# A change to a kernel

A Trainium2 kernel in raw Bass. Each change is traced through the code before it is run; then its result is given, and at the end why.

## The inputs

The reference program's inputs, by name, type and shape:

~~~text
x: float32 [16, 128, 1024]
ctx_4096: float32 [16, 128, 1024]
L0_xattn_Wq: float32 [512, 128]
L0_xattn_Wk: float32 [512, 128]
L0_xattn_Wv: float32 [512, 128]
L0_xattn_Wo: float32 [128, 512]
L0_xattn_bo: float32 [128]
L0_xattn_g: float32 [1, 128, 1]
L0_ffn_qweight: int32 [512, 1024]
L0_ffn_scales: float32 [1024, 1]
L0_ffn_zeros: float32 [1024, 1]
L0_ffn_bias: float32 [1024]
~~~

## The kernel

This version passes the check below. Parts that the changes do not touch are left out, as marked.

~~~python
from contextlib import ExitStack
import numpy as np
import concourse.bass as bass
from concourse import mybir
F32 = mybir.dt.float32
F32R = mybir.dt.float32r
F16 = mybir.dt.float16
BF16 = mybir.dt.bfloat16
I32 = mybir.dt.int32
ALU = mybir.AluOpType
ACT = mybir.ActivationFunctionType
AX_X = mybir.AxisListType.X
P = 128
BANK = 512
STEPS = 8
# ... lines 16 to 23 left out
TURNED = 2
PAIRS = STEPS // 2
ROUND = 1.5 * 2.0 ** 23
def build(nc, x, ctx_in, wq, wk, wv, wo, bo, g, qweight, scales, zeros, bias, out):
    NB, DIM, N = x.shape
    HID = wq.shape[0]
    DH = 64
    HEADS = HID // DH
    HC = HID // P
    TC = N // P
    HALVES = N // BANK
    OUT = qweight.shape[1]
    RC = qweight.shape[0] // P
# ... lines 37 to 39 left out
    with ExitStack() as ctx:
        def sb(name, shape, dt=F32):
            return ctx.enter_context(nc.sbuf_tensor(name, shape, dt))
        def psum(name, shape):
            return ctx.enter_context(nc.psum_tensor(name, shape, F32))
        def sem(name):
            return ctx.enter_context(nc.semaphore(name))
        ident = sb("ident", [P, P])
        ones = sb("ones", [P, 1])
        v_abs = sb("v_abs", [P, 1])
        v_top = sb("v_top", [P, 1])
# ... lines 51 to 59 left out
        wk_hi = sb("wk_hi", [P, HID], F32R)
        wk_lo = sb("wk_lo", [P, HID], F32R)
# ... lines 62 to 73 left out
        c_hi = sb("c_hi", [P, N], F32R)
# ... lines 75 to 95 left out
        q_exp = sb("q_exp", [P, QR, HID])
# ... lines 97 to 100 left out
        k_exp = sb("k_exp", [P, 2, N])
        k_nmax = sb("k_nmax", [P, HC])
# ... lines 103 to 111 left out
        q_tok_hi = [sb(f"q_tok_hi{r}", [P, 2 * HID], F16) for r in range(2)]
        q_tok_lo = [sb(f"q_tok_lo{r}", [P, 2 * HID], F16) for r in range(2)]
        q_hi = sb("q_hi", [P, STEPS, HC, P], F16)
        q_lo = sb("q_lo", [P, STEPS, HC, P], F16)
        m_t = sb("m_t", [P, HID])
        g_parts = sb("g_parts", [P, 2, HC, P], F16)
# ... lines 118 to 120 left out
        n2 = sb("n2", [P, TC])
        rn = sb("rn", [P, TC])
# ... lines 123 to 136 left out
        ffn_rows = sb("ffn_rows", [P, OUT], BF16)
        x2n_hi, x2n_lo = (spare[:].bitcast(F16)[:, h * N:(h + 1) * N] for h in range(2))
        rs2_part = sb("rs2_part", [P, 2])
        x2_parts = sb("x2_parts", [P, 2, TC, P], F16)
# ... lines 141 to 149 stand in the diff
        k_flat = q_exp[:].rearrange("p t h -> p (t h)")
        wq_in = k_flat[:, 0:HID].rearrange("p (k c) -> p k c", k=HC)
        wk_in = k_flat[:, HID:2 * HID].rearrange("p (k c) -> p k c", k=HC)
        wv_in = k_flat[:, 2 * HID:3 * HID].rearrange("p (k c) -> p k c", k=HC)
        wo_in = k_flat[:, 3 * HID:4 * HID]
        wo_t = k_flat[:, 4 * HID:5 * HID].rearrange("p (k o) -> p k o", k=HC)
        ps_q = psum("ps_q", [P, BANK])
        ps_k = psum("ps_k", [P, HALVES * BANK])
# ... lines 158 to 164 stand in the diff
        rows_loaded = sem("rows_loaded")
        qw_loaded = sem("qw_loaded")
# ... lines 167 to 175 left out
        vo_ready = sem("vo_ready")
# ... lines 177 to 182 left out
        w_converted = sem("w_converted")
# ... lines 184 to 197 left out
        qmax_done = sem("qmax_done")
        qsub_done = sem("qsub_done")
# ... lines 200 to 208 left out
        kexp_done = sem("kexp_done")
        tk_ready = sem("tk_ready")
        tk_moved = sem("tk_moved")
# ... lines 212 to 226 left out
        vabs_ready = sem("vabs_ready")
        vtop_done = sem("vtop_done")
        cabs_done = sem("cabs_done")
        cabs_ready = sem("cabs_ready")
        ctop_done = sem("ctop_done")
# ... lines 232 to 262 left out
        y_ready = sem("y_ready")
        ymul_done = sem("ymul_done")
# ... lines 265 to 270 stand in the diff
            return q_packed[m] if high else q_low[m]
        FIRST, LAST = -1, NB + 2
        TK = 2 * (HC - TURNED)
# ... lines 274 to 278 left out
        def halves(ap):
            return [ap[:, h * BANK:(h + 1) * BANK] for h in range(HALVES)]
# ... lines 281 to 284 left out
        def _(sp):
            def load_x(b, s):
                sp.dma_start(x_in[s][:], x[b]).then_inc(x_loaded[s], 16)
            def load_c(b, s):
                sp.dma_start(c_in[s][:], ctx_in[b]).then_inc(c_loaded[s], 16)
            load_x(0, 0)
            sp.dma_start(wq_in, wq.rearrange("(k p) c -> p k c", p=P)).then_inc(wqk_loaded, 16)
            sp.dma_start(wk_in, wk.rearrange("(k p) c -> p k c", p=P)).then_inc(wqk_loaded, 16)
            load_c(0, 0)
            sp.dma_start(wo_in, wo).then_inc(wo_loaded, 16)
            for dst, src in (
                (wv_in, wv.rearrange("(k p) c -> p k c", p=P)),
                (bo_col[:], bo.rearrange("(p a) -> p a", a=1)),
                (gs_col[:], g.rearrange("a p b -> (a p) b")),
            ):
                sp.dma_start(dst, src).then_inc(wvo_loaded, 16)
            for k, src in enumerate((scales.rearrange("(t p) a -> t (p a)", p=P),
                                     zeros.rearrange("(t p) a -> t (p a)", p=P),
                                     bias.rearrange("(t p) -> t p", p=P))):
                sp.dma_start(rows_in[:, k, :], src).then_inc(rows_loaded, 16)
            for m in range(RC):
                sp.dma_start(q_packed[m], qweight[m * P:(m + 1) * P, :]).then_inc(qw_loaded, 16)
            load_x(1, 1)
            load_c(1, 1)
            sp.dma_start(scale_bc[:], scales.rearrange("o a -> (a o)").partition_broadcast(P)).then_inc(scale_spread, 16)
            sp.wait_ge(consts_made, 11)
            def place_rows(part):
                sp.wait_ge(rows_split, (1, 3, 4)[part])
                for r in range(4):
                    row = 32 * part + r
                    sp.dma_start(ffn_rows[row:row + 1, :].rearrange("a (t c) -> a t c", t=TC),
                                 row_parts[:, r // 3, part, :]).then_inc(rows_placed, 16)
            def turn_q(b, p, name):
                tok, turned, done, turned_sem = ((q_tok_hi, q_hi, qhi_done, qhi_turned) if name == "hi" else
                                                 (q_tok_lo, q_lo, qlo_done, qlo_turned))
# ... lines 320 to 327 stand in the diff
                tok, turned, done, turned_sem = ((k_hi, k_t_hi, khi_done, khi_turned) if name == "hi" else
                                                 (k_lo, k_t_lo, klo_done, klo_turned))
                sp.wait_ge(done, TURNED * b + j + 1)
                if b > 0:
                    sp.wait_ge(m_ready, b)
                sp.dma_start_transpose(turned[:, :, j * P:(j + 1) * P], tok[j][:]).then_inc(turned_sem, 16)
            def iteration(i, s, do_a, do_c, do_f):
                a, c, f = i, i - 1, i - 2
                if i == NB:
                    turn_q(END, 3, "hi")
                    turn_q(END, 3, "lo")
                    for turned, tok, done, turned_sem in ((x2_hi, x2n_hi, x2hi_done, x2hi_turned),
                                                          (x2_lo, x2n_lo, x2lo_done, x2lo_turned)):
                        sp.wait_ge(done, END)
                        sp.wait_ge(y_ready, 2 * f)
                        sp.dma_start_transpose(turned[:], tok[:]).then_inc(turned_sem, 16)
                    sp.wait_ge(y_done, 2 * f)
                    sp.dma_start(out[f - 1], y[:]).then_inc(y_stored, 16)
                    sp.wait_ge(y_done, 2 * END)
                    sp.dma_start(out[f], y[:]).then_inc(y_stored, 16)
                    return
                if i == NB + 1:
                    for part, cols in enumerate((slice(0, BANK), slice(BANK, BANK + 256), slice(BANK + 256, N))):
                        sp.wait_ge(y_done, 2 * END + part + 1)
                        sp.dma_start(out[END][:, cols], y_last[:, cols]).then_inc(y_stored, 16)
# ... lines 353 to 355 left out
                if do_f:
                    sp.wait_ge(x2hi_done, f + 1)
                    if f == 0:
                        sp.wait_ge(w_converted, 2 * RC)
                    else:
                        sp.wait_ge(y_ready, 2 * f)
                    sp.dma_start_transpose(x2_hi, x2n_hi).then_inc(x2hi_turned, 16)
                if do_a:
                    turn_k(a, 0, "lo")
                if do_f:
                    sp.wait_ge(x2lo_done, f + 1)
                    sp.dma_start_transpose(x2_lo, x2n_lo).then_inc(x2lo_turned, 16)
# ... lines 368 to 385 left out
                if do_f and i != END:
                    sp.wait_ge(y_done, 2 * (f + 1))
                    sp.dma_start(out[f], y[:]).then_inc(y_stored, 16)
# ... lines 389 to 393 left out
            sp.wait_ge(y_stored, 16 * (NB + 2))
        @block.gpsimd
        def _(pool):
            nc.gpsimd.memset(ident[:], 0.0).then_inc(consts_made, 1)
# ... lines 398 to 409 left out
            def iteration(i, s, do_n, do_a, do_c, do_f):
# ... lines 411 to 441 left out
                def low_k(b, j):
                    pool.wait_ge(khi_done, TURNED * b + j + 1)
                    if begun(b):
                        pool.wait_ge(klo_turned, 16 * TURNED * b)
                    nc.gpsimd.tensor_tensor(k_lo[j][:], k_exp[:, j, :], k_hi[j][:], ALU.subtract).then_inc(klo_done, 1)
# ... lines 447 to 452 left out
                def add_x2(h):
                    pool.wait_ge(att_done, 2 * c + h + 1)
                    if h == 0:
                        pool.wait_ge(xres_loaded, 16 * (c + 1))
                        if i == 1:
                            pool.wait_ge(w_converted, 2 * RC)
                        else:
                            pool.wait_ge(x2n_done, c)
                    nc.gpsimd.tensor_tensor(halves(x2)[h], halves(og)[h], halves(x_res)[h], ALU.add).then_inc(x2_done, 1)
# ... lines 462 to 471 left out
                def add_y(h):
                    pool.wait_ge(ymul_done, 2 * f + h + 1)
                    nc.gpsimd.tensor_tensor(halves(y)[h], halves(y)[h], halves(x2)[h], ALU.add).then_inc(y_done, 1)
# ... lines 475 to 484 left out
                if i == NB:
# ... lines 486 to 488 left out
                    nc.gpsimd.tensor_tensor(halves(y)[1], halves(y)[1], halves(x2)[1], ALU.add).then_inc(y_done, 1)
# ... lines 490 to 542 left out
        def _(act):
            def set_up():
                act.wait_ge(wt_ready, 1)
                nc.scalar.activation(wk_hi[:], ps_ta[:], ACT.Copy).then_inc(whi_done, 1)
            def move_vo():
                act.wait_ge(vo_ready, 1)
                for q in range(2):
                    nc.scalar.activation(vo[:].rearrange("p (k q o) -> p q k o", q=2, o=P)[:, q],
                                         ps_o[q][:].rearrange("p (k o) -> p k o", k=HC), ACT.Copy).then_inc(vo_moved, 1)
            def convert_nibble(m, high):
                act.wait_ge(nibble_done, 2 * m + high + 1)
                nc.scalar.activation(w_int[:, high, m], nibble_of(m, high), ACT.Copy).then_inc(w_converted, 1)
            def iteration(i, s, do_n, do_a, do_c, do_f):
                n, a, c, f = i + 1, i, i - 1, i - 2
                def exp_k(b, sums, j):
                    act.wait_ge(kmax_done, 4 * b + j + 1)
                    bias = k_nmax[:, j:j + 1]
                    if j < TURNED:
                        if begun(b):
                            act.wait_ge(kexp_done, 4 * (b - 1) + j + 1)
                        nc.scalar.activation(k_bias[:, j:j + 1], bias, ACT.Identity,
                                             bias=k_lift[:]).then_inc(kbias_done, 1)
                        act.wait_ge(kbias_done, TURNED * b + j + 1)
                        bias = k_bias[:, j:j + 1]
                    held, of = (j - 2, b) if j >= 2 else (j + 2, b - 1)
                    if of >= 0:
                        if held < TURNED:
# ... lines 570 to 576 stand in the diff
                    if begun(b):
                        act.wait_ge(khi_turned, 16 * TURNED * b)
                        act.wait_ge(klo_done, TURNED * (b - 1) + j + 1)
                    nc.scalar.activation(k_hi[j][:], k_exp[:, j, :], ACT.Copy).then_inc(khi_done, 1)
                def high_c():
                    act.wait_ge(c_loaded[1 - s], loads(n, 1 - s))
                    if begun(8 * n):
                        act.wait_ge(k_ready, 8 * n)
                    nc.scalar.activation(c_hi[:], c_in[1 - s][:], ACT.Copy).then_inc(chi_done, 1)
                def move_rs():
                    act.wait_ge(rs_ready, f + 1)
                    if begun(2 * f):
                        act.wait_ge(y_ready, 2 * f)
                    nc.scalar.activation(rs_t[:], ps_o[1][:, 0:P], ACT.Copy).then_inc(rs_moved, 1)
                def part_rows(part):
                    if part == 0:
                        act.wait_ge(zero_steps, 5)
                    act.wait_ge(rows_split, 2 * part)
                    nc.scalar.activation(row_parts[:, :, part, :], rows_in[:, 1:3, :], ACT.Copy).then_inc(rows_split, 1)
                def load_ahead():
                    if i == 1:
                        act.wait_ge(rows_placed, 16 * 12)
                    if do_c:
                        if begun(c):
# ... lines 601 to 623 left out
                def exp_q(j):
                    act.wait_ge(qsub_done, 8 * a + j + 1)
                    nc.scalar.activation(q_exp[:, j, :], q_exp[:, j, :], ACT.Exp, scale=w_unit[:]).then_inc(qexp_done, 1)
# ... lines 627 to 636 left out
                def move_tk(k):
                    t0, fc = 4 * (k % 2), k // 2
                    act.wait_ge(tk_ready, TK * a + k + 1)
                    if k == 0 and begun(a):
                        act.wait_ge(m_ready, a)
                    nc.scalar.activation(k_t[:, t0:t0 + 4, fc * P:(fc + 1) * P],
                                         (ps_ta, ps_tb)[k % 2][:].rearrange("p (t c) -> p t c", t=4),
                                         ACT.Copy).then_inc(tk_moved, 1)
# ... lines 645 to 654 left out
                def move_m(b):
                    act.wait_ge(m_ready, b + 1)
                    if begun(b):
                        act.wait_ge(g_ready, b)
                    if b == 0:
                        act.wait_ge(gfit_steps, 4)
                        act.wait_ge(rows_split, 4)
                    nc.scalar.activation(m_t[:], ps_m[:], ACT.Identity, scale=g_fit[:]).then_inc(m_moved, 1)
                def square(h):
                    if i == 1 and h == 0:
                        act.wait_ge(bogs_done, 1)
                        act.wait_ge(w_converted, 4)
# ... lines 667 to 681 left out
                def split_rs(b, total):
# ... lines 683 to 685 left out
                    nc.scalar.activation(rs_parts[:, 0:3, 0], total[:].to_broadcast([P, 3]), ACT.Copy).then_inc(rs_steps, 1)
# ... lines 687 to 693 left out
                    nc.scalar.activation(rs_parts[:, 0:3, 2], rs_parts[:, 0:3, 1], ACT.Identity, bias=rs_rest[:],
# ... lines 695 to 697 left out
                def high_x2():
                    act.wait_ge(rstd2_steps, 4 * (f + 1))
                    if f == 0:
                        act.wait_ge(w_converted, 2 * RC)
                    if begun(f):
                        act.wait_ge(x2hi_turned, 16 * f)
                        act.wait_ge(x2lo_done, f)
                    nc.scalar.activation(x2n_hi.rearrange("p (t r) -> p t r", t=2), turned_x2(), ACT.Identity,
                                         bias=nmr2[:], scale=rstd2[:]).then_inc(x2hi_done, 1)
                def normalise_x2():
                    if begun(f):
                        act.wait_ge(rs_steps, 4 * f)
                    nc.scalar.activation(x2n, turned_x2(), ACT.Identity, bias=nmr2[:], scale=rstd2[:],
                                         accum_out=rs2[:]).then_inc(x2n_done, 1)
                if i == FIRST:
                    high_x()
                    high_c()
# ... lines 715 to 717 left out
                    nc.scalar.activation(wo_t, ps_tb[:].rearrange("p (k o) -> p k o", k=HC),
                                         ACT.Copy).then_inc(wot_moved, 1)
                    act.wait_ge(wfit_steps, 3)
                    nc.scalar.activation(wq_hi[:], ps_q[:], ACT.Identity, scale=w_fit[:]).then_inc(whi_done, 1)
# ... lines 722 to 730 stand in the diff
                    high_q(END, 3)
                    act.wait_ge(x2_done, 2 * c)
# ... lines 733 to 742 left out
                    nc.scalar.activation(rs_t[:], ps_ta[:, 0:P], ACT.Copy).then_inc(rs_moved, 1)
                    return
                if i == NB + 1:
                    act.wait_ge(rstd2_steps, 4 * NB)
                    for h in range(HALVES):
                        nc.scalar.activation(x2n[:, h, :], x2_last[:].rearrange("p (r t) -> p t r", t=2)[:, h, :],
                                             ACT.Identity, bias=nmr2[:], scale=rstd2[:],
                                             accum_out=rs2_part[:, h:h + 1]).then_inc(x2n_done, 1)
                    act.wait_ge(y_ready, 2 * f)
                    for h in range(HALVES):
                        act.wait_ge(tx_ready, h + 1)
                        nc.scalar.activation(x2_hi[:, 4 * h:4 * h + 4, :],
                                             ps_o[h][:].rearrange("p (t c) -> p t c", t=4),
                                             ACT.Copy).then_inc(txhi_done, 1)
                    act.wait_ge(x2n_done, NB + 1)
                    nc.scalar.activation(rs2[:], rs2_part[:, 0:1], ACT.Identity,
                                         bias=rs2_part[:, 1:2]).then_inc(rs2_added, 1)
                    act.wait_ge(rs2_added, 1)
                    split_rs(f, rs2)
                    act.wait_ge(rs_ready, f + 1)
# ... lines 763 to 795 stand in the diff
                    high_x()
                    move_m(a)
                    norm_x()
                    load_ahead()
                    exp_k(n, 1 - s, 0)
                    high_k(n, 0)
                    move_tc(0)
                    exp_k(n, 1 - s, 1)
                    move_tc(1)
                    return
                if i > 1:
                    move_m(c)
# ... lines 808 to 810 left out
                exp_q(0)
                high_k(a, 1)
                exp_k(a, s, 2)
                high_q(c, 2)
# ... lines 815 to 820 stand in the diff
                exp_k(a, s, 3)
                if do_f:
                    move_rs()
# ... lines 824 to 835 stand in the diff
                load_ahead()
                high_q(a, 1)
                exp_q(6)
                if do_n:
# ... lines 840 to 842 left out
                    exp_k(n, 1 - s, 0)
                    high_k(n, 0)
                exp_q(7)
                if do_n:
                    move_tc(1)
                if do_n:
                    exp_k(n, 1 - s, 1)
# ... lines 850 to 853 left out
        def _(dve):
            def low_wk():
                dve.wait_ge(whi_done, 1)
                nc.vector.tensor_tensor(wk_lo[:], ps_ta[:], wk_hi[:].bitcast(F32), ALU.subtract).then_inc(wlo_done, 1)
# ... lines 858 to 861 left out
            def set_up_rows():
                dve.wait_ge(rows_loaded, 48)
                scale, zero = rows_in[:, 0, :], rows_in[:, 1, :]
                nc.vector.reciprocal(inv_scale, scale).then_inc(zero_steps, 1)
                dve.wait_ge(zero_steps, 1)
                nc.vector.tensor_tensor(zero, zero, inv_scale, ALU.mult).then_inc(zero_steps, 1)
                dve.wait_ge(zero_steps, 2)
                nc.vector.tensor_scalar(zero, zero, ROUND, None, ALU.add).then_inc(zero_steps, 1)
                dve.wait_ge(zero_steps, 3)
                nc.vector.tensor_scalar(zero, zero, ROUND, -1.0, ALU.subtract, ALU.mult).then_inc(zero_steps, 1)
                row_bias = rows_in[:, 2, :]
                nc.vector.tensor_tensor(row_bias, row_bias, inv_scale, ALU.mult).then_inc(zero_steps, 1)
                nc.vector.tensor_copy(ident16[:], ident[:]).then_inc(ident16_done, 1)
            def set_up_gains():
                dve.wait_ge(vo_moved, 2)
                nc.vector.tensor_reduce(v_abs[:], vo[:], op=ALU.max, axis=AX_X,
# ... lines 878 to 884 stand in the diff
                dve.wait_ge(gfit_steps, 1)
                nc.vector.reciprocal(g_fit[:], g_unit[:]).then_inc(gfit_steps, 1)
                nc.vector.tensor_scalar(g_back[:], g_unit[:], q_scale / Q_RANGE, None, ALU.mult).then_inc(gfit_steps, 1)
                dve.wait_ge(gfit_steps, 3)
                dve.wait_ge(gs_done, 1)
                nc.vector.tensor_scalar(gs_back[:], g_back[:], gs_col[:], None, ALU.mult).then_inc(gfit_steps, 1)
# ... lines 891 to 896 stand in the diff
                nc.vector.tensor_scalar(nibble_of(m, 1), q_packed[m], 4, 15, ALU.logical_shift_right,
                                        ALU.bitwise_and).then_inc(nibble_done, 1)
            def iteration(i, s, do_n, do_a, do_c, do_f):
                n, a, c, f = i + 1, i, i - 1, i - 2
                def max_k(b, j):
                    dve.wait_ge(k_ready, 8 * b + 2 * j + 2)
                    if begun(4 * (b - 1) + j + 1):
# ... lines 904 to 916 stand in the diff
                    if begun(4 * (a - 1) + j // 2 + 1):
                        dve.wait_ge(qlo_done, 4 * (a - 1) + j // 2 + 1)
                    nc.vector.tensor_tensor(q_exp[:, j, :].rearrange("p (h d) -> p h d", h=HEADS), heads,
                                            q_nmax[:, j, :].unsqueeze(2).to_broadcast([P, HEADS, DH]),
                                            ALU.add).then_inc(qsub_done, 1)
                def sum_q(b, p):
                    two = slice(2 * p, 2 * p + 2)
                    dve.wait_ge(qexp_done, 8 * b + 2 * p + 2)
                    nc.vector.tensor_reduce(q_sum[:, two, :], q_exp[:, two, :].rearrange("p t (h d) -> p t h d", h=HEADS),
                                            op=ALU.add, axis=AX_X).then_inc(qsum_done, 1)
                    dve.wait_ge(qsum_done, 4 * b + p + 1)
                    nc.vector.reciprocal(q_rec[:, two, :], q_sum[:, two, :]).then_inc(qrec_done, 1)
                def scale_last_q():
# ... lines 930 to 936 left out
                    nc.vector.tensor_tensor(pair, pair, rec.unsqueeze(2).to_broadcast([P, 2 * HEADS, DH]),
                                            ALU.mult).then_inc(qs_done, 1)
                def fit_c():
                    dve.wait_ge(ctop_done, n + 1)
                    if begun(n):
# ... lines 942 to 954 left out
                def floor_n2():
# ... lines 956 to 958 left out
                    nc.vector.tensor_scalar(n2[:], ps_o[0][:, 0:TC], NORM_FLOOR_SQ, None, ALU.max).then_inc(n2_moved, 1)
                def stats_x2(source):
                    if begun(4 * c):
                        dve.wait_ge(rstd2_steps, 4 * c)
                    for h in range(HALVES):
                        dve.wait_ge(x2_done, 2 * c + h + 1)
                        nc.vector.bn_stats(stats2[:, h, :], halves(source)[h]).then_inc(stats2_part, 1)
                    dve.wait_ge(stats2_part, 2 * (c + 1))
                    nc.vector.bn_aggr(mv2[:], stats2[:].rearrange("p a b -> p (a b)")).then_inc(stats2_done, 1)
                def invert_k():
                    dve.wait_ge(kexp_done, 4 * (a + 1))
# ... lines 970 to 997 left out
                def attend(b, h):
                    dve.wait_ge(rb_ready, 2 * b + h + 1)
                    dve.wait_ge(og_done, 2 * b + h + 1)
                    nc.vector.tensor_tensor(halves(og)[h], halves(og)[h], ps_o[h][:], ALU.mult).then_inc(att_done, 1)
                def add_x(b, h, x2_of):
# ... lines 1003 to 1006 left out
                    nc.vector.tensor_tensor(halves(x2_of)[h], halves(og)[h], halves(x_res)[h], ALU.add).then_inc(x2_done, 1)
                def write_y(b, h, y_of, x2_of):
# ... lines 1009 to 1014 left out
                    nc.vector.tensor_tensor(halves(y_of)[h], halves(y_of)[h], halves(x2_of)[h], ALU.add).then_inc(y_done, 1)
# ... lines 1016 to 1027 left out
                def stats_x():
# ... lines 1029 to 1032 left out
                    for h in range(HALVES):
                        nc.vector.bn_stats(stats1[:, h, :], halves(x_in[1 - s])[h]).then_inc(stats1_part, 1)
# ... lines 1035 to 1037 left out
                def top_c():
                    dve.wait_ge(cabs_ready, n + 1)
                    nc.vector.tensor_reduce(c_top[:], ps_o[1][:, 0:P], op=ALU.max, axis=AX_X).then_inc(ctop_done, 1)
                if i == FIRST:
# ... lines 1042 to 1049 left out
                    nc.vector.tensor_reduce(w_top[:], ps_m[:, 0:P], op=ALU.max, axis=AX_X).then_inc(wfit_steps, 1)
# ... lines 1051 to 1061 left out
                if i == NB:
                    dve.wait_ge(y_ready, 2 * f)
                    nc.vector.tensor_tensor(halves(y)[1], ps_q[:], halves(scale_bc)[1], ALU.mult).then_inc(ymul_done, 1)
                    low_x2(f)
                    for h in range(HALVES):
                        dve.wait_ge(n2_ready, NB + h)
                        nc.vector.tensor_scalar(n2[:, 4 * h:4 * h + 4], halves(ps_k)[h][:, 4 * h:4 * h + 4], NORM_FLOOR_SQ,
                                                None, ALU.max).then_inc(n2_moved, 1)
                    dve.wait_ge(rstd2_steps, 4 * c)
                    for h in range(HALVES):
# ... lines 1072 to 1074 left out
                        nc.vector.bn_stats(stats2[:, h, :], halves(x2_last)[h]).then_inc(stats2_part, 1)
# ... lines 1076 to 1079 left out
                if i == NB + 1:
                    for h in range(HALVES):
                        dve.wait_ge(txhi_done, h + 1)
                        nc.vector.tensor_tensor(x2_lo[:, 4 * h:4 * h + 4, :],
                                                ps_o[h][:].rearrange("p (t c) -> p t c", t=4),
# ... lines 1085 to 1087 left out
                    for quarter in range(2):
                        cols = slice(BANK + quarter * 256, BANK + quarter * 256 + 256)
                        dve.wait_ge(y_ready, 2 * f + quarter + 2)
                        nc.vector.tensor_tensor(y_last[:, cols], (ps_q, ps_k)[quarter][:, 0:256], scale_bc[:, cols],
                                                ALU.mult).then_inc(ymul_done, 1)
                        dve.wait_ge(ymul_done, 2 * f + quarter + 2)
                        nc.vector.tensor_tensor(y_last[:, cols], y_last[:, cols], x2_last[:, cols],
                                                ALU.add).then_inc(y_done, 1)
# ... lines 1096 to 1117 stand in the diff
                    sum_q(a, 1)
                    shift_q(6)
                    stats_x()
                    mean_x()
                    shift_q(7)
# ... lines 1123 to 1125 left out
                    max_k(n, 0)
                    split_g(a)
                    sum_q(a, 2)
                    max_k(n, 1)
                    low_tc(n, 1 - s, 0)
                    sum_q(a, 3)
                    return
# ... lines 1133 to 1143 stand in the diff
                shift_q(3)
                if do_f:
# ... lines 1146 to 1150 left out
                shift_q(4)
                invert_k()
                sum_q(a, 1)
                if do_f and i != END:
                    scale_y(1)
                shift_q(5)
# ... lines 1157 to 1159 left out
                shift_q(6)
# ... lines 1161 to 1163 left out
                if i == END:
                    shift_q(7)
                    sum_q(a, 2)
                    sum_q(a, 3)
# ... lines 1168 to 1177 left out
                sum_q(a, 2)
                max_k(n, 0)
                low_tc(n, 1 - s, 0)
                if do_c:
                    for h in range(HALVES):
                        attend(c, h)
                shift_q(7)
                if do_c:
                    stats_x2(x2)
                max_k(n, 1)
                sum_q(a, 3)
            pipeline(iteration)
        @block.tensor
        def _(pe):
            pe.wait_ge(consts_made, 11)
            pe.wait_ge(wqk_loaded, 32)
            for w, ps in ((wk_in, ps_ta), (wq_in, ps_q)):
                for k in range(HC):
                    last = nc.tensor.transpose(ps[:, k * P:(k + 1) * P], w[:, k, :], ident[:])
                last.then_inc(wt_ready, 1)
            pe.wait_ge(wo_loaded, 16)
            for k in range(HC):
                last = nc.tensor.transpose(ps_tb[:, k * P:(k + 1) * P], wo_in[:, k * P:(k + 1) * P], ident[:])
            last.then_inc(wt_ready, 1)
            def set_up_vo():
# ... lines 1203 to 1208 stand in the diff
                                            wo_t[rows, h // 2, :], start=True, stop=True)
# ... lines 1210 to 1216 stand in the diff
                    nc.tensor.matmul(ps, lhs_lo, rhs_hi, start=start, stop=False)
                    nc.tensor.matmul(ps, lhs_hi, rhs_lo, start=False, stop=False)
                    return nc.tensor.matmul(ps, lhs_hi, rhs_hi, start=False, stop=stop)
                def project_k(b, j, parts=(0, 1)):
                    fc = slice(j * P, (j + 1) * P)
                    if j == 0:
                        pe.wait_ge(chi_done, b + 1)
# ... lines 1224 to 1233 stand in the diff
                    if j == 0:
                        pe.wait_ge(xnhi_done, a + 1)
                        pe.wait_ge(xnlo_done, a + 1)
                        if a == 0:
                            pe.wait_ge(wlo_done, 2)
                    if begun(8 * a + j):
                        pe.wait_ge(qsub_done, 8 * a + j)
                    three(ps_q[:], xn_hi[s][:, tc], xn_lo[s][:, tc], wq_hi[:], wq_lo[:]).then_inc(q_ready, 1)
                def transpose_c(h):
                    pe.wait_ge(c_loaded[1 - s], loads(n, 1 - s))
                    if i == FIRST and h == 0:
                        pe.wait_ge(wlo_done, 1)
                    elif i == FIRST:
# ... lines 1247 to 1252 stand in the diff
                                                   c_in[1 - s][:, tok:tok + P], ident[:])
                    last.then_inc(tc_ready, 1)
                def spread_c():
# ... lines 1256 to 1260 left out
                    nc.tensor.transpose(ps_o[1][:, 0:P], c_abs[:].to_broadcast([P, P]), ident[:]).then_inc(cabs_ready, 1)
                def transpose_k(k):
                    pe.wait_ge(kexp_done, 4 * a + TURNED + k // 2 + 1)
# ... lines 1264 to 1266 left out
                    else:
                        pe.wait_ge(tk_moved, TK * a + k - 1)
                    for t in range(4):
                        tok = (4 * (k % 2) + t) * P
                        last = nc.tensor.transpose((ps_ta, ps_tb)[k % 2][:, t * P:(t + 1) * P],
                                                   k_exp[:, (TURNED + k // 2) % 2, tok:tok + P], ident[:])
                    last.then_inc(tk_ready, 1)
                def mix_m(t0, t1):
                    if t0 == 0:
                        pe.wait_ge(khi_turned, 16 * TURNED * (a + 1))
                        pe.wait_ge(klo_turned, 16 * TURNED * (a + 1))
# ... lines 1278 to 1285 stand in the diff
                            pe.wait_ge(ymul_done, 2 * (f + 1) - (i == END))
                    for t in range(t0, t1):
                        three(ps_m[:, 0:TURNED * P], c_t_hi[s][:, t, :], c_t_lo[s][:, t, :], k_t_hi[:, t, :],
                              k_t_lo[:, t, :], start=(t == 0), stop=False)
                        last = nc.tensor.matmul(ps_m[:, TURNED * P:], c_t[s][:, t, :], k_t[:, t, :], start=False,
                                                stop=(t == TC - 1))
                    if t1 == TC:
                        last.then_inc(m_ready, 1)
                def norm_rows():
                    pe.wait_ge(sq_done, 2 * (c + 1))
                    pe.wait_ge(og_done, 2 * c + 1)
                    for t in range(TC):
                        last = nc.tensor.matmul(ps_o[0][:, t:t + 1], sq[:, t * P:(t + 1) * P], ones[:],
                                                start=True, stop=True)
                    last.then_inc(n2_ready, 1)
                def spread_rn():
                    pe.wait_ge(rn_done, c + 1)
                    pe.wait_ge(og_done, 2 * (c + 1))
                    if do_n:
                        pe.wait_ge(ctop_done, n + 1)
                    for t in range(TC):
                        last = nc.tensor.transpose(ps_o[t // 4][:, (t % 4) * P:(t % 4 + 1) * P],
                                                   rn[:, t:t + 1].to_broadcast([P, P]), ident[:])
                        if t % 4 == 3:
                            last.then_inc(rb_ready, 1)
                def mix_g(b):
                    pe.wait_ge(m_moved, b + 1)
                    if b == 0:
                        pe.wait_ge(vo_moved, 2)
                    if begun(2 * b):
                        pe.wait_ge(att_done, 2 * b)
                    for h in range(HEADS):
                        rows = slice(DH * (h % 2), DH * (h % 2) + DH)
                        last = nc.tensor.matmul(ps_o[0][rows, (h // 2) * P:(h // 2 + 1) * P],
                                                m_t[:, h * DH:(h + 1) * DH], vo[:, h * P:(h + 1) * P],
                                                start=True, stop=True)
                    last.then_inc(g_ready, 1)
                def mix_out(h):
                    if h == 0:
                        pe.wait_ge(ghi_done, c + 1)
                        pe.wait_ge(glo_done, HC * (c + 1))
# ... lines 1327 to 1365 left out
                def spread_last_rs():
                    pe.wait_ge(rs_steps, 4 * (f + 1))
                    pe.wait_ge(rs_moved, f)
                    pe.wait_ge(tk_moved, TK * NB)
# ... lines 1370 to 1378 left out
                def feed_forward(h, passes):
                    for part in passes:
                        if part == 0:
                            if h == 0:
                                if i == 2:
                                    pe.wait_ge(w_converted, 2 * RC)
# ... lines 1385 to 1402 left out
                if i == NB:
# ... lines 1404 to 1411 left out
                    pe.wait_ge(kexp_done, 4 * NB)
# ... lines 1413 to 1433 left out
                if i == NB + 1:
                    pe.wait_ge(att_done, 2 * NB)
                    for h in range(HALVES):
                        pe.wait_ge(x2n_done, NB + h)
                        for t in range(4):
                            k = 4 * h + t
                            turned = nc.tensor.transpose(ps_o[h][:, t * P:(t + 1) * P], og[:, k * P:(k + 1) * P], ident[:])
                        turned.then_inc(tx_ready, 1)
                    pe.wait_ge(ymul_done, 2 * END - 1)
                    for h in range(HALVES):
# ... lines 1444 to 1446 left out
                    for h in range(HALVES):
# ... lines 1448 to 1454 left out
                if i == FIRST:
                    spread_c()
                    pe.wait_ge(wabs_done, 1)
                    nc.tensor.transpose(ps_m[:, 0:P], w_abs[:].to_broadcast([P, P]), ident[:]).then_inc(wabs_ready, 1)
                    transpose_c(0)
                    project_k(n, 0)
                    transpose_c(1)
                    return
# ... lines 1463 to 1491 stand in the diff
                    mix_g(c)
                project_k(a, 2)
                project_q(1)
                mix_out(0)
                project_k(a, 3)
                transpose_k(0)
                transpose_k(1)
                project_q(2)
# ... lines 1500 to 1502 left out
                project_q(3)
# ... lines 1504 to 1506 left out
                project_q(4)
# ... lines 1508 to 1510 left out
                project_q(5)
                if do_c:
                    mix_out(1)
                project_q(6)
# ... lines 1515 to 1549 left out
~~~

## The check

Each version is built for the chip and then run in the instruction-level simulator with its race detector on. The run must end, and the outputs must be finite and agree with the reference within bounds. A version can fail by a data race, a semaphore race, a deadlock, NaN or inf, wrong values, a read of memory that it has not written, or a refusal by the build. The simulator fills memory that was never written with NaN and refuses most reads of bytes that still belong to an earlier tile.

## Change 1, to the kernel above

~~~diff
--- before.py
+++ after.py
@@ -141,9 +141,8 @@
         x2_hi, x2_lo = x2_parts[:, 0], x2_parts[:, 1]
         y = sb("y", [P, OUT])
         q_packed = [t[:].bitcast(I32) for t in (og, sq, spare, x2)]
-        q_lo_flat = q_lo[:].rearrange("p t c r -> p (t c r)").bitcast(I32)
         q_low = [y[:].bitcast(I32), x2_parts[:].rearrange("p a t c -> p (a t c)").bitcast(I32),
-                 q_lo_flat[:, 0:OUT], q_lo_flat[:, OUT:2 * OUT]]
+                 y[:].bitcast(I32), x2_parts[:].rearrange("p a t c -> p (a t c)").bitcast(I32)]
         rows_in = m_t[0:TC, 0:3 * P].rearrange("t (k p) -> t k p", k=3)
         inv_scale = m_t[0:TC, 3 * P:4 * P]
         row_parts = x_res[0:TC].bitcast(BF16)[:, 0:6 * P].rearrange("t (a k p) -> t a k p", a=2, k=3)
@@ -158,7 +157,8 @@
         ps_ta = psum("ps_ta", [P, BANK])
         ps_tb = psum("ps_tb", [P, BANK])
         ps_m = psum("ps_m", [P, BANK])
-        ps_o = [psum(f"ps_o{h}", [P, BANK]) for h in range(2)]
+        ps_oo = psum("ps_o", [P, HALVES * BANK])
+        ps_o = [ps_oo[:, h * BANK:(h + 1) * BANK] for h in range(2)]
         wqk_loaded = sem("wqk_loaded")
         wo_loaded = sem("wo_loaded")
         wvo_loaded = sem("wvo_loaded")
@@ -265,6 +265,8 @@
         y_done = sem("y_done")
         def begun(value):
             return value > 0
+        def k_bank(b, j):
+            return ps_oo if b == 0 and j % 2 == 1 else ps_k
         def loads(b, s):
             return 8 * (b - s) + 16
         def nibble_of(m, high):
@@ -320,8 +322,6 @@
                 sp.wait_ge(done, 4 * b + p + 1)
                 if b > 0:
                     sp.wait_ge(out_ready, 2 * (b - 1) + p // 2 + 1)
-                elif name == "lo":
-                    sp.wait_ge(w_converted, 2 * RC)
                 sp.dma_start_transpose(turned[:, 2 * p:2 * p + 2, :, :].rearrange("p t c r -> p (t c) r"),
                                        tok[p % 2][:]).then_inc(turned_sem[p], 16)
             def turn_k(b, j, name):
@@ -570,7 +570,7 @@
                             act.wait_ge(klo_done, TURNED * of + held + 1)
                         else:
                             act.wait_ge(tk_ready, TK * of + 2 * (held - TURNED) + 2)
-                    nc.scalar.activation(k_exp[:, j % 2, :], ps_k[:], ACT.Exp, bias=bias,
+                    nc.scalar.activation(k_exp[:, j % 2, :], k_bank(b, j)[:], ACT.Exp, bias=bias,
                                          accum_out=k_sum[:, sums, j:j + 1]).then_inc(kexp_done, 1)
                 def high_k(b, j):
                     act.wait_ge(kexp_done, 4 * b + j + 1)
@@ -722,9 +722,10 @@
                     act.wait_ge(wvo_loaded, 48)
                     nc.scalar.mul(gs_col[:], gs_col[:], g_scale).then_inc(gs_done, 1)
                     move_tc(0)
-                    exp_k(n, 1 - s, 0)
+                    for j in range(TURNED):
+                        exp_k(n, 1 - s, j)
+                        high_k(n, j)
                     move_tc(1)
-                    high_k(n, 0)
                     return
                 if i == NB:
                     move_m(c)
@@ -763,33 +764,26 @@
                     nc.scalar.activation(rs_t[:], ps_ta[:, 0:P], ACT.Copy).then_inc(rs_moved, 1)
                     return
                 if i == 0:
+                    exp_k(a, s, 2)
                     exp_q(0)
-                    exp_k(a, s, 1)
+                    exp_k(a, s, 3)
+                    move_tk(0)
+                    exp_q(1)
+                    for k in range(1, TK):
+                        move_tk(k)
                     move_vo()
-                    high_k(a, 1)
-                    exp_q(1)
-                    exp_k(a, s, 2)
+                    part_rows(0)
+                    high_c()
                     convert_nibble(0, 0)
                     exp_q(2)
                     convert_nibble(0, 1)
-                    exp_k(a, s, 3)
-                    move_tk(0)
-                    move_tk(1)
-                    part_rows(0)
-                    high_c()
-                    move_tk(2)
-                    move_tk(3)
+                    exp_q(3)
                     convert_nibble(1, 0)
-                    exp_q(3)
+                    part_rows(1)
                     convert_nibble(1, 1)
-                    part_rows(1)
                     exp_q(4)
-                    convert_nibble(2, 0)
-                    convert_nibble(2, 1)
                     exp_q(5)
                     high_q(a, 0)
-                    convert_nibble(3, 0)
-                    convert_nibble(3, 1)
                     exp_q(6)
                     high_q(a, 1)
                     exp_q(7)
@@ -815,6 +809,8 @@
                 if do_f:
                     split_rs(f, rs2)
                 exp_q(1)
+                if i == 1:
+                    convert_nibble(2, 0)
                 high_q(c, 3)
                 move_tk(0)
                 move_tk(1)
@@ -824,12 +820,17 @@
                 exp_q(2)
                 if do_n:
                     high_c()
+                if i == 1:
+                    convert_nibble(2, 1)
                 squares(0)
                 exp_q(3)
                 high_q(a, 0)
                 move_tk(2)
                 move_tk(3)
                 exp_q(4)
+                if i == 1:
+                    convert_nibble(3, 0)
+                    convert_nibble(3, 1)
                 exp_q(5)
                 if do_c:
                     squares(1)
@@ -878,7 +879,7 @@
                                         apply_absolute_value=True).then_inc(vabs_done, 1)
             def set_up_top():
                 dve.wait_ge(vabs_ready, 1)
-                nc.vector.tensor_reduce(v_top[:], ps_m[:, 0:P], op=ALU.max, axis=AX_X).then_inc(vtop_done, 1)
+                nc.vector.tensor_reduce(v_top[:], ps_ta[:, 0:P], op=ALU.max, axis=AX_X).then_inc(vtop_done, 1)
                 dve.wait_ge(vtop_done, 1)
                 nc.vector.tensor_scalar(g_unit[:], v_top[:], UNIT_FLOOR, C_RANGE * P / G_RANGE, ALU.max,
                                         ALU.mult).then_inc(gfit_steps, 1)
@@ -891,6 +892,8 @@
             def pick_nibbles(m):
                 if m == 0:
                     dve.wait_ge(qw_loaded, 16 * RC)
+                if m >= 2:
+                    dve.wait_ge(w_converted, 4)
                 nc.vector.tensor_scalar(nibble_of(m, 0), q_packed[m], 0, 15, ALU.logical_shift_right,
                                         ALU.bitwise_and).then_inc(nibble_done, 1)
                 dve.wait_ge(nibble_done, 2 * m + 1)
@@ -904,13 +907,11 @@
                         dve.wait_ge(kexp_done, 4 * (b - 1) + j + 1)
                     if begun(b) and j < TURNED:
                         dve.wait_ge(kbias_done, TURNED * (b - 1) + j + 1)
-                    nc.vector.tensor_reduce(k_nmax[:, j:j + 1], ps_k[:], op=ALU.max, axis=AX_X,
+                    nc.vector.tensor_reduce(k_nmax[:, j:j + 1], k_bank(b, j)[:], op=ALU.max, axis=AX_X,
                                             negate=True).then_inc(kmax_done, 1)
                 def shift_q(j):
                     heads = ps_q[:].rearrange("p (h d) -> p h d", h=HEADS)
                     dve.wait_ge(q_ready, 8 * a + j + 1)
-                    if i == 0 and j == 2:
-                        dve.wait_ge(vo_ready, 1)
                     nc.vector.tensor_reduce(q_nmax[:, j, :], heads, op=ALU.max, axis=AX_X,
                                             negate=True).then_inc(qmax_done, 1)
                     dve.wait_ge(qmax_done, 8 * a + j + 1)
@@ -1096,22 +1097,20 @@
                     return
                 if i == 0:
                     shift_q(0)
-                    set_up_rows()
                     max_k(a, 1)
+                    max_k(a, 2)
                     low_tc(a, s, 1)
                     shift_q(1)
+                    max_k(a, 3)
+                    set_up_rows()
+                    shift_q(2)
                     pick_nibbles(0)
-                    max_k(a, 2)
-                    shift_q(2)
+                    shift_q(3)
                     pick_nibbles(1)
-                    max_k(a, 3)
-                    pick_nibbles(2)
-                    pick_nibbles(3)
-                    shift_q(3)
                     set_up_gains()
                     shift_q(4)
+                    sum_q(a, 0)
                     set_up_top()
-                    sum_q(a, 0)
                     invert_k()
                     shift_q(5)
                     abs_c()
@@ -1133,11 +1132,15 @@
                 shift_q(0)
                 if i > 1:
                     split_g(c)
+                else:
+                    pick_nibbles(2)
                 max_k(a, 2)
                 low_tc(a, s, 1)
                 if do_f:
                     low_x2(f)
                 shift_q(1)
+                if i == 1:
+                    pick_nibbles(3)
                 max_k(a, 3)
                 shift_q(2)
                 sum_q(a, 0)
@@ -1203,6 +1206,7 @@
                 pe.wait_ge(wot_moved, 1)
                 pe.wait_ge(wvo_loaded, 48)
                 pe.wait_ge(ctop_done, 1)
+                pe.wait_ge(kexp_done, HC)
                 for h in range(HEADS):
                     rows = slice(DH * (h % 2), DH * (h % 2) + DH)
                     last = nc.tensor.matmul(ps_o[h % 2][:, (h // 2) * P:(h // 2 + 1) * P], wv_in[rows, h // 2, :],
@@ -1210,7 +1214,8 @@
                 last.then_inc(vo_ready, 1)
             def set_up_spread():
                 pe.wait_ge(vabs_done, 1)
-                nc.tensor.transpose(ps_m[:, 0:P], v_abs[:].to_broadcast([P, P]), ident[:]).then_inc(vabs_ready, 1)
+                pe.wait_ge(tk_moved, TK - 1)
+                nc.tensor.transpose(ps_ta[:, 0:P], v_abs[:].to_broadcast([P, P]), ident[:]).then_inc(vabs_ready, 1)
             def iteration(i, s, do_n, do_a, do_c, do_f):
                 n, a, c, f = i + 1, i, i - 1, i - 2
                 def three(ps, lhs_hi, lhs_lo, rhs_hi, rhs_lo, start=True, stop=True):
@@ -1224,10 +1229,14 @@
                         pe.wait_ge(clo_done, b + 1)
                         if b == 0:
                             pe.wait_ge(wlo_done, 1)
-                    if begun(4 * b + j):
+                    if b > 0:
                         pe.wait_ge(kexp_done, 4 * b + j)
+                    elif j == 1:
+                        pe.wait_ge(ctop_done, 1)
+                    elif j > 1:
+                        pe.wait_ge(kexp_done, j - 1)
                     for h in parts:
-                        three(halves(ps_k)[h], wk_hi[:, fc], wk_lo[:, fc], halves(c_hi)[h],
+                        three(halves(k_bank(b, j))[h], wk_hi[:, fc], wk_lo[:, fc], halves(c_hi)[h],
                               halves(c_lo)[h]).then_inc(k_ready, 1)
                 def project_q(j):
                     tc = slice(j * P, (j + 1) * P)
@@ -1247,6 +1256,8 @@
                         pe.wait_ge(wot_moved, 1)
                     else:
                         pe.wait_ge(tk_moved, TK * n + h - 1)
+                        if i == 0:
+                            pe.wait_ge(vtop_done, 1)
                     for t in range(4):
                         tok = (4 * h + t) * P
                         last = nc.tensor.transpose((ps_ta, ps_tb)[h][:, t * P:(t + 1) * P],
@@ -1278,8 +1289,6 @@
                         pe.wait_ge(tk_moved, TK * (a + 1))
                         pe.wait_ge(tc_moved, 2 * (a + 1))
                         pe.wait_ge(ctlo_done, 2 * (a + 1))
-                        if i == 0:
-                            pe.wait_ge(vtop_done, 1)
                         if do_c:
                             pe.wait_ge(m_moved, c + 1)
                         if do_f:
@@ -1463,29 +1472,28 @@
                 project_q(0)
                 if i == 0:
                     project_k(a, 1)
-                    set_up_vo()
+                    project_k(a, 2)
                     project_q(1)
-                    project_k(a, 2)
-                    project_q(2)
                     project_k(a, 3)
                     transpose_k(0)
                     transpose_k(1)
-                    project_q(3)
+                    project_q(2)
                     transpose_k(2)
                     transpose_k(3)
+                    set_up_vo()
+                    project_q(3)
+                    mix_m(0, 4)
                     project_q(4)
                     set_up_spread()
+                    mix_m(4, TC)
                     project_q(5)
-                    mix_m(0, 4)
-                    project_q(6)
                     transpose_c(0)
                     spread_c()
-                    mix_m(4, 6)
+                    project_k(n, 0)
+                    project_q(6)
+                    mix_g(a)
                     project_q(7)
-                    mix_m(6, TC)
-                    project_k(n, 0)
                     transpose_c(1)
-                    mix_g(a)
                     project_k(n, 1)
                     return
                 if i > 1:
~~~

### Trace

1. The hunks in order.
 - `q_low[2]`, `q_low[3]` now reuse `y` and `x2_parts` instead of `q_lo`.
 - `ps_o` becomes two views of one two-bank tensor, `ps_oo`. `k_bank` sends batch 0, odd j, to `ps_oo`.
 - `turn_q` loses its `w_converted` wait for "lo".
 - `exp_k` and `max_k` read `k_bank(b, j)`.
 - ACT at FIRST does j = 0 and 1. ACT at i == 0 is reordered, and converts of m = 2, 3 move to i == 1.
 - `set_up_top` and `set_up_spread` move from `ps_m` to `ps_ta`, with a new wait `tk_moved >= TK - 1`.
 - `pick_nibbles(m >= 2)` waits `w_converted >= 4` and runs at i == 1.
 - `shift_q` loses `if i == 0 and j == 2: dve.wait_ge(vo_ready, 1)`.
 - DVE at i == 0 is reordered.
 - `set_up_vo` gains `kexp_done >= HC`. `project_k` gets new waits for b == 0.
 - `transpose_c` gains `vtop_done` and `mix_m` loses it. PE at i == 0 is reordered, with `set_up_vo` now after `transpose_k(3)`.

2. Nibble buffers. Does the second use of `y` and `x2_parts` overwrite nibbles not yet converted? `w_converted` is incremented only by ACT, in order: (0,0), (0,1), (1,0), (1,1) give 4. `pick_nibbles(2)` and `(3)` wait for 4, so both old low buffers have been read. `nibble_done` then runs 5..8, and convert(2,0) waits 5, (2,1) 6, (3,0) 7, (3,1) 8. The later writer of `x2_parts` printed for f == 0 waits `w_converted, 2 * RC`, which is 8. PE's first feed-forward at i == 2 waits the same, and `y` follows it. This closes.

3. Does moving conversions to i == 1 block a cycle? Pool's `add_x2` waits for `w_converted` 8, but first `att_done`, which comes from `attend` late in DVE's iteration. ACT reaches convert(3,1) after `exp_q(4)`, needing only `shift_q(4)` and `pick_nibbles(3)`, which follows `shift_q(1)`. No printed loop. Pool's own order is partly left out.

4. The removed `turn_q` wait guarded nibbles inside `q_lo`. No nibble name points there now, so nothing is left to guard.

5. `k_bank` for batch 0. `project_k(0,1)` writes `ps_oo`, whose second half held the `spread_c` result that `top_c` reads. `elif j == 1: pe.wait_ge(ctop_done, 1)` covers that. `project_k(0,2)` rewrites `ps_k` after `kexp_done` 1, meaning j = 0 has been exponentiated. `project_k(0,3)` rewrites `ps_oo` after `kexp_done` 2. Each exp waits for its `kmax_done`, so the DVE read is covered as well. `set_up_vo` writes `ps_o` only after `kexp_done` 4. `project_k(1, j)` waits `kexp_done` 4 + j. Banks agree.

6. ACT blocks at FIRST on `exp_k(0,1)`, which needs `kmax_done` 2. DVE gives that at i == 0 after `shift_q(0)`, which needs `project_q(0)`. Its waits are `xnhi_done`, `xnlo_done`, and `wlo_done` 2. `high_x()` is issued on ACT before that point; the producer of `xnlo_done` is not printed. `low_tc(a, s, 1)` comes after `max_k(a, 2)`, which needs `kexp_done` 1 through PE only. `exp_k(0,1)` is therefore not waiting on `move_tc(1)`. No cycle appears.

7. Transposes of k. `transpose_k(2)` needs `kexp_done` 4 and `tk_moved` 1; `(3)` needs `tk_moved` 2. ACT runs `exp_k(2)`, `exp_q(0)`, `exp_k(3)`, `move_tk(0)`, `exp_q(1)`, `move_tk(1)`. `exp_q(1)` needs `qsub_done` 2, from `shift_q(1)`, which DVE runs before `max_k(a, 3)`. All of it can proceed.

8. The spread of `v_abs`. It writes `ps_ta` after `tk_moved` 3, and moves 0 and 2 are the two that read `ps_ta`. `transpose_c(0)` rewrites `ps_ta` after `vtop_done`. This closes.

9. The removed `vo_ready` wait. What did it protect? The set-up weights lie inside `q_exp`: `wv_in = k_flat[:, 2 * HID:3 * HID]...`, where `k_flat` is `q_exp` flattened as (t h). Columns 2*HID to 3*HID are exactly `q_exp[:, 2, :]`. Likewise `wo_t` is `q_exp[:, 4, :]`.

10. Who reads `wv_in`? `set_up_vo` on PE: `nc.tensor.matmul(ps_o[h % 2]..., wv_in[rows, h // 2, :], wo_t[rows, ...])`. Who overwrites it? `shift_q(2)` on DVE: `tensor_tensor(q_exp[:, j, :]..., heads, ..., ALU.add)` with j = 2. Before, the `vo_ready` wait at j == 2 stood between them.

11. Does another chain order the two now? `shift_q(2)` waits `q_ready` 3 and `qmax_done` 3; the `qlo_done` wait needs `begun(4 * (a - 1) + 2)`, that is -2 > 0, which is false. `q_ready` 3 comes from `project_q(2)`. PE's order is `project_q(2)`, `transpose_k(2)`, `transpose_k(3)`, `set_up_vo`, so that increment precedes `set_up_vo`. Nothing makes DVE wait for the matmuls. DVE's own predecessors, `max_k(a, 3)` (`k_ready` 8) and `set_up_rows` (`rows_loaded`), do not either.

12. Can the opposite order hold? `set_up_vo` waits `wot_moved`, `wvo_loaded`, `ctop_done` 1 and `kexp_done` 4; the transposes before it wait `tk_moved` 2. The ACT work behind those needs `qsub_done` 2 at most, through `exp_q(1)`. None reaches `qsub_done` 3. So the write and the read of `q_exp[:, 2, :]` are unordered both ways. The Trainium skill's architecture page says engines run in parallel and synchronize only through semaphores, and calls unsynced access to the same memory a real hazard.

13. `wo_t` in slot 4: `shift_q(4)` waits `q_ready` 5, from `project_q(4)`, after `set_up_vo` on PE. The skill's TensorE page says matmuls start and complete in program order, so this slot is safe. Slot 3, `wo_in`, was read by PE before any `project_q`. Only slot 2 is open.

14. The remaining order: `part_rows(0)` needs `zero_steps` 5, from `set_up_rows` before `shift_q(2)`. `set_up_gains` waits `vo_moved` 2 after `shift_q(3)`, which needs only PE past `set_up_vo`. No hang precedes the finding.

15. Forecast: the race detector should report DVE's `shift_q(2)` write of `q_exp[:, 2, :]` against PE's `set_up_vo` read of `wv_in`, in the first batch. Spoiled `vo` values would be a consequence where the write lands first, but the unordered pair exists on every schedule and ranks first.

Verdict before the run: it fails with a data race (chance of passing: 4 in 100).

### Result

The version failed with a data race.

~~~text
RaceCondition: Single-core race (core 0)
READ(q_exp) without proper synchronization with prior op WRITE(q_exp) which is DVE instruction #31, but this READ is only synchronized with DVE instructions through #23.
Prior Instruction I-3903 : DVE TensorTensor wait:S[qmax_done]>=3 out=[dt.float32@q_exp_set+1024:[[4096, 128], [1, 512]]] in=[dt.float32@ps_q_set:[[512, 128], [1, 512]], dt.float32@q_nmax_set+16:[[64, 128], [1, 8], [0, 64]]] op=AluOpType.add  update:S[qsub_done]++1
Current Instruction I-6135 :  PE Matmult wait:S[kexp_done]>=4 out=[dt.float32@ps_o_set:[[1024, 128], [1, 128]]] in=[dt.float32@q_exp_set+2048:[[4096, 64], [1, 128]], dt.float32@q_exp_set+1024:[[4096, 64], [1, 128]]] start_tensor_calc=True stop_tensor_calc=True tile_size=(64, 128) tile_position=(0, 0) 
~~~

## Trying a fix

Steps 9 to 12 hold: `q_exp_set+1024` is slot 2, DVE #31 is `shift_q(2)`, and PE, synchronized only through #23, is `set_up_vo`. Restore the `vo_ready` wait. Separately, `mix_g(a)` waits on `move_m(a)`, behind `exp_q(7)`, which needs the later `project_q(7)`: move it.

~~~diff
--- before.py
+++ after.py
@@ -913,4 +913,6 @@
                     heads = ps_q[:].rearrange("p (h d) -> p h d", h=HEADS)
                     dve.wait_ge(q_ready, 8 * a + j + 1)
+                    if i == 0 and j == 2:
+                        dve.wait_ge(vo_ready, 1)
                     nc.vector.tensor_reduce(q_nmax[:, j, :], heads, op=ALU.max, axis=AX_X,
                                             negate=True).then_inc(qmax_done, 1)
@@ -1492,7 +1494,7 @@
                     project_k(n, 0)
                     project_q(6)
-                    mix_g(a)
                     project_q(7)
                     transpose_c(1)
+                    mix_g(a)
                     project_k(n, 1)
                     return
~~~

`vo_ready` follows the last set-up matmul, so slot 2 is then free. `set_up_vo` needs `kexp_done` 4 and two moves, all reachable with `qsub_done` 2, so the wait closes no cycle. With `mix_g(a)` after `project_q(7)`, `exp_q(7)` and `move_m(a)` can finish. The main risk is `project_k(n, 0)` before `project_q(6)`: the producer of `clo_done` is not printed, and neither is most of Pool's order. Chance of passing: 77 in 100.

The patched version passed the check.

The run confirms that the race is gone and that both edits together pass in the simulator; the patched version was not run on a chip. The patch cures the fault. It gives up the unordered overlap of `shift_q(2)` with `set_up_vo`, and a place for `mix_g(a)` at which PE could not go on. Placing `set_up_vo()` just before `project_q(2)` would also order the pair, through `q_ready` 3 (not run). The `mix_g(a)` hunk was not tested alone.

## Why change 1 failed

The rule is in the architecture page of the Trainium skill: engines synchronize only through semaphores, and unsynced access to the same memory is a real hazard. Before the change, `set_up_vo` came before `project_q(1)`, and the `vo_ready` wait held `shift_q(2)`; either one ordered the pair, and the change took both away. A chip could multiply shifted logits in place of `wv` (not run).

For the second fault, found in the code and shown by no run: a wait must not stand ahead, on its own engine, of work that its producer needs.

The trace in hindsight. The forecast was right. Steps 9 to 12 decided it: the removed `vo_ready` wait, the slot arithmetic for `wv_in`, and the absence of another chain.

Step 3 is wrong that ACT needs only `shift_q(4)` and `pick_nibbles(3)` to reach the last conversion: `squares(0)` and `move_tk(3)`, among others, also stand ahead of it on ACT. Steps 3 and 6 rest partly on left-out lines (Pool's order, the producer of `xnlo_done`). The patched version, which keeps the `k_bank` and nibble changes, settles those doubts for the simulator. Step 13's claim that only slot 2 is open fits the printed waits and the clean run.

The trace missed the deadlock around `mix_g(a)`, later in the first batch. Step 14 says only that no hang precedes the race, which holds, but it did not follow the order to the end.

To carry over. When a semaphore wait is deleted, find every buffer that the wait guarded, aliased set-up views included. Then check, in the new order of every engine, whether another chain still orders each pair of accesses that the wait kept apart. After the first fault is found, follow the new order to the end of the iteration, since a deadlock may lie behind it.
